# A change to a kernel

A Trainium2 kernel in raw Bass. Each change is traced through the code before it is run; then its result is given, and at the end why.

## The inputs

From the reference program:

~~~python
kernel_name = 'mk_xattn_ffn_d2_seqx_r8_9327f2'
~~~

The reference program's inputs, by name, type and shape:

~~~text
x: float32 [128, 64, 128]
ctx_1024: float32 [128, 64, 128]
L0_xattn_Wq: float32 [128, 128]
L0_xattn_bq: float32 [128]
L0_xattn_Wo: float32 [128, 128]
L0_xattn_bo: float32 [128]
L0_ffn_centroids: float32 [64, 128]
L0_ffn_expert_biases: float32 [64]
L0_ffn_Ws_up: float32 [128, 64]
L0_ffn_Ws_down: float32 [64, 128]
L0_ffn_W_up: float32 [64, 128, 64]
L0_ffn_W_down: float32 [64, 64, 128]
L1_xattn_Wq: float32 [128, 128]
L1_xattn_bq: float32 [128]
L1_xattn_Wk: float32 [128, 128]
L1_xattn_bk: float32 [128]
L1_xattn_Wv: float32 [128, 128]
L1_xattn_bv: float32 [128]
L1_xattn_Wo: float32 [128, 128]
L1_xattn_bo: float32 [128]
L1_ffn_weight: float32 [128, 128]
L1_ffn_ln_gamma: float32 [128]
L1_ffn_ln_beta: float32 [128]
~~~

## The kernel

This version passes the check below. Parts that the changes do not touch are left out, as marked.

~~~python
from contextlib import ExitStack
import numpy as np
import concourse.bass as bass
from concourse import mybir
F32 = mybir.dt.float32
F32R = mybir.dt.float32r
BF16 = mybir.dt.bfloat16
F16 = mybir.dt.float16
I32 = mybir.dt.int32
ALU = mybir.AluOpType
ACT = mybir.ActivationFunctionType
AX = mybir.AxisListType
P = 128
S = 64
D = 128
TILES = 64
H = 16
HD = D // H
E = 64
FH = 64
PAIRS = E // 2 + 1
# ... lines 22 to 24 left out
BIG = 1e10
# ... lines 26 to 46 left out
    def step(t, r):
        for stage, lag in stages:
            if live(t, lag, count):
                stage(t - lag, (r - lag) % 4)
    return step
def attention(nc, cst, dram, x, ctxT, x_res, raw, held, norms, routing, sem, n_tiles=TILES):
    peeled = 16
    pieces = n_tiles // 4 - peeled // 4
    piece = PAIRS * P // pieces
    with ExitStack() as mem:
        def sb(name, shape, dt=F32):
            return mem.enter_context(nc.sbuf_tensor(name, shape, dt))
        def psum(name, shape, dt=F32):
            return mem.enter_context(nc.psum_tensor(name, shape, dt))
        st = sb("a_stats", [P, 2, 6])
        mv = sb("a_mv", [P, 2, 2])
        ve = sb("a_ve", [P, 2, 1])
        rstd = sb("a_rstd", [P, 2, 1])
        xn = sb("a_xn", [P, 2, D])
        xcT = sb("xcT", [P, 4, 2, P])
        qkT = sb("qkT", [P, 2, 2, 2, S])
        kx = sb("kx", [P, 2, 2, 4, S])
        vx = sb("vx", [P, 4, 8, 2, 2, 9])
        prob = sb("prob", [P, 2, H, S])
        pT = sb("pT", [P, 2, 8, P])
        mx = sb("mx", [P, 2, H])
# ... lines 73 to 85 stand in the diff
        wabs = sb("s_wabs", [P, 1])
        wrec = sb("s_wrec", [P, 1])
        pj = psum("pj", [P, 4, P])
        pt_in = pj[:, 3, :]
        pj_aff = pj[:, 0:2, :].rearrange("p a (b e) -> p (a b) e", e=E)
        ps = psum("ps", [P, 4, 512])[:, :, 0:4 * S].rearrange("p g (h k) -> p g h k", k=S)
        ppT = psum("ppT", [P, 8, P])
        pob = psum("pob", [P, 512])
        po = pob[:, 0:144].rearrange("p (h d) -> p h d", d=9)
        po_turned = pob[:, 144:272]
        po_out = pob[:, 272:400]
        p_beta = pob[:, 400:401]
        p_bias = pob[0:3, 144:272]
        loaded = [sem(f"a_loaded{r}") for r in range(4)]
        stats = sem("a_stats_done")
        mean_var = sem("a_mean_var")
        rstd_done = sem("a_rstd_done")
        normed = sem("a_normed")
        biased = sem("a_biased")
        turned = sem("a_turned")
        turned_out = sem("a_turned_out")
        projected = sem("a_projected")
        qk_out = sem("a_qk_out")
        v_out = sem("a_v_out")
        keys = sem("a_keys")
        scored = sem("a_scored")
# ... lines 112 to 117 left out
        recip = sem("a_recip")
        scaled = sem("a_scaled")
        o_turned = sem("a_o_turned")
        o_out = sem("a_o_out")
        wo_done = sem("a_wo_done")
        added = sem("a_added")
        preset = sem("a_preset")
        raw_padded = sem("a_raw_padded")
        raw_landed = sem("a_raw_landed")
        high = sem("a_high")
        idle = {e: sem(f"a_idle_{e}") for e in ("dve", "sp", "pool")}
        first_landed = sem("s_first_landed")
        second_landed = sem("s_second_landed")
        weights_landed = sem("s_weights_landed")
        tables_landed = sem("s_tables_landed")
        preset_dve = sem("s_preset_dve")
        masked = sem("s_masked")
        broadcast = sem("s_broadcast")
        bias_made = sem("s_bias_made")
        bias_out = sem("s_bias_out")
        w_turned = sem("s_w_turned")
        w_out = sem("s_w_out")
        w_summed = sem("s_w_summed")
        w_chain = sem("s_w_chain")
        raw_read = sem("a_raw_read")
        o_bias_made = sem("s_o_bias_made")
        o_bias_out = sem("s_o_bias_out")
# ... lines 145 to 152 stand in the diff
        tables += [(cst[name][:], dram[name]) for name in ("dft", "idft_corr", "idft_conv")]
        tables += [(cst[name][:], dram[name].unsqueeze(1)) for name in ("ln_gamma", "ln_beta")]
        tables += [(braw[:, k, :], dram[name].unsqueeze(0).to_broadcast([3, D])) for k, name in ((0, "bq1"), (1, "bk1"))]
        def by_group(t):
            return t.rearrange("p (g h) -> p g h", h=4)
        with nc.Block() as block:
            @block.sync
            def _(sp):
                def step(t, r):
                    if not live(t, 0, n_tiles):
                        return
                    wait_apart(sp, projected, t - 3, idle["sp"])
                    wait_apart(sp, stats, 2 * (t - 3), idle["sp"])
                    sp.dma_start(x_res[:, bass.ds(t, 1), :], x[bass.ds(t, 1)].rearrange("a p d -> p a d")).then_inc(loaded[r], 16)
                    sp.dma_start(xcT[:, r, 1, :], ctxT[:, bass.ds(t * P, P)]).then_inc(loaded[r], 16)
                    if isinstance(t, int) and t == 3:
                        with nc.allow_non_contiguous_dma("biases by column, 128 words each"):
                            for dst, src in late_weights:
                                sp.dma_start(dst, src).then_inc(weights_landed, 16)
                    if isinstance(t, int) and t == 4:
                        with nc.allow_non_contiguous_dma("biases by column, 128 words each"):
                            for dst, src in tables:
                                sp.dma_start(dst, src).then_inc(tables_landed, 16)
                    if isinstance(t, int) and t in weight_loads:
                        at_least(sp, raw_padded, 1)
                        for dst, src in weight_loads[t]:
                            sp.dma_start(dst, src).then_inc(raw_landed, 16)
                def up_rows(q):
                    return (raw[:, 0, 16 * q * FH:16 * (q + 1) * FH].rearrange("p (e f) -> p e f", f=FH),
                            dram["W_up"][16 * q:16 * (q + 1)].rearrange("e d f -> d e f"))
                def down_rows(k, q):
                    return (raw[64 * k:64 * k + 64, 1, 16 * q * P:16 * (q + 1) * P].rearrange("f (j d) -> f j d", d=D),
                            dram["W_down"].rearrange("(j k) f d -> k f j d", k=2)[k][:, 16 * q:16 * (q + 1)])
                weight_loads = {
                    5: [up_rows(0)], 6: [up_rows(1)], 7: [up_rows(2)], 8: [up_rows(3)],
                    9: [down_rows(0, 0)], 10: [down_rows(1, 0)], 11: [down_rows(0, 1)], 12: [down_rows(1, 1)],
                    13: [(raw[:, 0, E // 2 * P:E // 2 * P + FH], dram["Ws_up"]), (raw[0:FH, 1, E // 2 * P:], dram["Ws_down"])],
# ... lines 190 to 195 left out
            def _(dve):
# ... lines 197 to 207 left out
                                            rstd[:, r % 2, :], ALU.subtract, ALU.mult).then_inc(normed, 1)
                def row_max(t, r):
                    at_least(dve, scored, t + 1)
                    nc.vector.tensor_reduce(by_group(mx[:, r % 2, :]), ps, AX.X, ALU.max).then_inc(maxed, 1)
                def shift(t, r):
                    at_least(dve, maxed, t + 1)
                    at_least(dve, p_turned, t - 1)
                    nc.vector.tensor_tensor(prob[:, r % 2].rearrange("p (g h) k -> p g h k", h=4), ps,
                                            by_group(mx[:, r % 2, :]).unsqueeze(3).to_broadcast([P, 4, 4, S]),
                                            ALU.subtract).then_inc(shifted, 1)
                def invert_sum(t, r):
                    at_least(dve, weighed, t + 1)
                    nc.vector.reciprocal(rden[:, r % 2, :], po[:, :, 8]).then_inc(recip, 1)
                def scale_out(t, r):
                    at_least(dve, recip, t + 1)
                    at_least(dve, o_turned, t - 1)
                    nc.vector.tensor_tensor(o[:, r % 2], po[:, :, 0:8], rden[:, r % 2, :].unsqueeze(2).to_broadcast([P, H, HD]),
                                            ALU.mult).then_inc(scaled, 1)
                def add_out(t, r):
                    at_least(dve, wo_done, t + 1)
                    at_least(dve, biased, t + 1)
                    nc.vector.tensor_tensor(x_res[:, bass.ds(t, 1), :], x_res[:, bass.ds(t, 1), :], po_out.unsqueeze(1),
                                            ALU.add).then_inc(added, 1)
                order = ((stats_of, 0), (invert_sum, 5), (aggregate, 0), (scale_out, 5), (shift, 3), (norm, 0),
                         (add_out, 5), (row_max, 2))
                turn = in_order(order, n_tiles)
# ... lines 234 to 242 stand in the diff
                        nc.vector.tensor_copy(cst["centT"][:], ppT[:, 1, 0:E]).then_inc(bias_out, 1)
                        dve.wait_ge(weights_landed, 16 * len(late_weights))
                        nc.vector.tensor_reduce(wabs[:], wt_raw, AX.X, ALU.add, apply_absolute_value=True).then_inc(w_chain, 1)
                    if isinstance(t, int) and t == 4:
                        dve.wait_ge(w_turned, 1)
                        nc.vector.tensor_copy(cst["w1T"][:], ppT[:, 4:8, :]).then_inc(w_out, 1)
                        dve.wait_ge(w_summed, 1)
                        nc.vector.tensor_scalar(cst["beta"][:], p_beta, 1.0 / (D * D), None, ALU.mult).then_inc(w_chain, 1)
                        dve.wait_ge(w_chain, 2)
                        nc.vector.tensor_scalar(wrec[:], cst["beta"][:], 1e-5, None, ALU.add).then_inc(w_chain, 1)
                        dve.wait_ge(o_bias_made, 1)
                        nc.vector.tensor_copy(braw[:, 2:4, :], p_bias.unsqueeze(1).to_broadcast([3, 2, D])).then_inc(o_bias_out, 1)
                    turn(t, r)
                    if isinstance(t, int) and t == 4:
                        dve.wait_ge(w_chain, 3)
                        nc.vector.reciprocal(wabs[:], wrec[:]).then_inc(w_chain, 1)
                    if isinstance(t, int) and t == 5:
                        dve.wait_ge(w_chain, 4)
                        nc.vector.tensor_scalar(cst["wt"][:], wt_raw, wabs[:], 1.5 * 2 ** 23, ALU.mult, ALU.add).then_inc(w_chain, 1)
                    if isinstance(t, int) and t == 6:
                        dve.wait_ge(w_chain, 5)
                        nc.vector.tensor_scalar(cst["wt"][:], cst["wt"][:], 1.5 * 2 ** 23, 1.0, ALU.subtract, ALU.min).then_inc(w_chain, 1)
                    if isinstance(t, int) and t == 7:
                        dve.wait_ge(w_chain, 6)
                        nc.vector.tensor_scalar(cst["wt"][:], cst["wt"][:], -1.0, None, ALU.max)
                    if isinstance(t, int) and t == 9:
# ... lines 269 to 292 left out
                nc.vector.memset(cst["mhalf"][:], -0.5)
                nc.vector.memset(cst["ones"][:], 1.0).then_inc(preset_dve, 1)
# ... lines 295 to 301 left out
            def _(pool):
                nc.gpsimd.memset(raw[:, :, E // 2 * P:], 0.0).then_inc(raw_padded, 1)
# ... lines 304 to 308 left out
                def expand(t, k):
                    at_least(pool, qk_out, t + 1)
                    at_least(pool, scored, t - 1)
                    nc.gpsimd.tensor_tensor(kx[:, k], qkT[:, k, 1].unsqueeze(2).to_broadcast([P, 2, 4, S]),
                                            cst["hmask"][:].unsqueeze(1).unsqueeze(3).to_broadcast([P, 2, 4, S]),
                                            ALU.mult).then_inc(keys, 1)
                def low_part(t, k):
                    cols = bass.ds((t // 4 - peeled // 4) * piece, piece)
                    wait_apart(pool, high, t // 2 + k + 1, idle["pool"])
                    nc.gpsimd.tensor_tensor(cst[("wul", "wdl")[k]][:, cols], raw[:, k, cols],
                                            cst[("wuh", "wdh")[k]][:, cols].bitcast(F32), ALU.subtract).then_inc(raw_read, 1)
                def step(t, r):
                    if isinstance(t, int) and t == 0:
                        pool.wait_ge(preset_dve, 1)
                    if isinstance(t, int) and t == 2:
                        pool.wait_ge(second_landed, 16 * len(second))
# ... lines 325 to 328 left out
                    if live(t, 0, n_tiles):
# ... lines 330 to 333 left out
                        nc.gpsimd.tensor_tensor(rstd[:, r % 2, :], ve[:, r % 2, :], cst["mhalf"][:], ALU.pow).then_inc(rstd_done, 1)
                    if live(t, 4, n_tiles):
                        at_least(pool, normed, t - 3)
                        nc.gpsimd.tensor_tensor(x_res[:, bass.ds(t - 4, 1), :], x_res[:, bass.ds(t - 4, 1), :],
                                                cst["boe"][:].unsqueeze(1), ALU.add).then_inc(biased, 1)
                    if isinstance(t, int) and t in bias_parts:
                        bias_parts[t]()
                    if isinstance(t, int) and t == 12:
                        norms.norm(pool, x_res, cst["mhalf"], 0, idle["pool"])
                    if not isinstance(t, int) and r % 2 == 1:
                        low_part(t - r, r // 2)
                def part(level):
                    return cst["ident"][0:3, level:level + 1]
                def bias_high():
                    pool.wait_ge(tables_landed, 16 * len(tables))
                    pool.wait_ge(o_bias_out, 1)
                    nc.gpsimd.tensor_scalar(braw[:, 0:2, :], braw[:, 0:2, :], float(S), None, ALU.mult).then_inc(parts, 1)
                    pool.wait_ge(parts, 1)
                    nc.gpsimd.tensor_copy(bpart[:], braw).then_inc(parts, 1)
                def bias_rest():
                    pool.wait_ge(parts, 2)
                    nc.gpsimd.tensor_tensor(braw, braw, bpart[:], ALU.subtract).then_inc(parts, 1)
                    nc.gpsimd.tensor_scalar(cst["bias3"][0:3], bpart[:], part(0), None, ALU.mult).then_inc(parts, 1)
                def bias_middle():
                    pool.wait_ge(parts, 4)
                    nc.gpsimd.tensor_copy(bpart[:], braw).then_inc(parts, 1)
                    pool.wait_ge(parts, 5)
                    nc.gpsimd.tensor_tensor(braw, braw, bpart[:], ALU.subtract).then_inc(parts, 1)
# ... lines 362 to 366 left out
                def bias_low():
                    pool.wait_ge(parts, 8)
                    nc.gpsimd.tensor_scalar(bpart[:], braw, part(2), None, ALU.mult).then_inc(parts, 1)
# ... lines 370 to 376 left out
                norms.norm(pool, x_res, cst["mhalf"], 1, idle["pool"])
            @block.scalar
            def _(act):
                with nc.allow_non_contiguous_dma("biases by column, 128 words each"):
                    for dst, src in first:
                        act.dma_start(dst, src).then_inc(first_landed, 16)
                    for dst, src in second:
                        act.dma_start(dst, src).then_inc(second_landed, 16)
                act.wait_ge(first_landed, 16 * len(first))
                def probs_out(t, r):
                    at_least(act, p_turned, t + 1)
                    at_least(act, weighed, t - 1)
                    nc.scalar.copy(pT[:, r % 2], ppT[:]).then_inc(p_out, 1)
# ... lines 390 to 397 left out
                def qk_copy(t, r):
                    at_least(act, projected, t + 1)
                    at_least(act, scored, t - 1)
                    nc.scalar.activation(qkT[:, r % 2].rearrange("p i b q -> p i (b q)"), pj[:, 0:2, :], ACT.Identity,
                                         bias=cst["bqc"][:]).then_inc(qk_out, 1)
# ... lines 403 to 409 left out
                                                 pj[64 * b:64 * b + 64, 2, :].rearrange("p (a c d) -> p a c d", c=2, d=8)[:, :, d, :])
                    ins.then_inc(v_out, 1)
                def exponent(t, r):
                    at_least(act, shifted, t + 1)
                    nc.scalar.activation(prob[:, r % 2], prob[:, r % 2], ACT.Exp).then_inc(exped, 1)
                act.sem_inc(high, peeled // 2)
                def high_part(t, k):
                    if isinstance(t, int) or k % 2:
                        return
                    if k == 0:
                        at_least(act, raw_landed, 16 * 10)
                    cols = bass.ds(((t - k) // 4 - peeled // 4) * piece, piece)
                    nc.scalar.copy(cst[("wuh", "wdh")[k // 2]][:, cols], raw[:, k // 2, cols]).then_inc(high, 1)
                def route(t, r):
                    if isinstance(t, int) and t == n_tiles - 4:
                        act.wait_ge(raw_read, n_tiles // 2 - peeled // 2)
                        routing.turned_copy(act, pj, 0)
                        routing.high_part(act, pj, 0)
                    if isinstance(t, int) and t == n_tiles - 3:
                        routing.affinities_out(act, pj_aff, 0)
                order = ((turned_copy, 1), (o_copy, 5), (probs_out, 4), (exponent, 3), (qk_copy, 1), (v_copy, 1), (high_part, 0),
                         (route, 5))
                pipeline(act, n_tiles, peeled, 4, in_order(order, n_tiles))
                routing.gates_copy(act, pj, 0)
            @block.tensor
            def _(pe):
# ... lines 436 to 444 stand in the diff
                            ins = nc.tensor.matmul(ps[64 * b:64 * b + 64, g], qkT[rows, r % 2, 0, b], kx[rows, r % 2, b],
                                                   start=False, stop=True)
                    ins.then_inc(scored, 1)
                def turn_probs(t, r):
                    at_least(pe, exped, t + 1)
                    at_least(pe, p_out, t)
                    for j in range(4):
                        nc.tensor.transpose(ppT[:, j, :], prob[:, r % 2, 2 * j:2 * j + 2].rearrange("p a k -> p (a k)"),
                                            cst["ident"][:])
                def turn_probs_on(t, r):
                    for j in range(4, 8):
                        ins = nc.tensor.transpose(ppT[:, j, :], prob[:, r % 2, 2 * j:2 * j + 2].rearrange("p a k -> p (a k)"),
                                                  cst["ident"][:])
                    ins.then_inc(p_turned, 1)
                def turn_in(t, r):
                    at_least(pe, normed, t + 1)
                    at_least(pe, v_out, t)
                    nc.tensor.transpose(pt_in, xn[:, r % 2, :], cst["ident"][:]).then_inc(turned, 1)
                def turn_o(t, r):
                    at_least(pe, scaled, t + 1)
                    nc.tensor.transpose(po_turned, o[:, r % 2].rearrange("p h d -> p (h d)"), cst["ident"][:]).then_inc(o_turned, 1)
                def project(t, r):
                    at_least(pe, turned_out, t + 1)
                    at_least(pe, loaded[r % 4], (t // 4) * 32 + 32 if isinstance(t, int) else (t - r % 4) * 8 + 32)
                    nc.tensor.matmul(pj[:, 0:2, :], cst["Wq"][:], xcT[:, r % 4], start=True, stop=True)
                    nc.tensor.matmul(pj[:, 2, :], xcT[:, r % 4, 1, :], cst["Wq"][:], start=True, stop=True).then_inc(projected, 1)
                def weigh(t, r):
                    at_least(pe, p_out, t + 1)
                    at_least(pe, v_out, t + 1)
                    at_least(pe, added, t)
                    for j in range(8):
                        for b in range(2):
                            q = slice(64 * b, 64 * b + 64)
                            ins = nc.tensor.matmul(po[q, 2 * j:2 * j + 2, :], pT[:, r % 2, j, q], vx[:, r % 4, j, b], start=True, stop=True)
                    ins.then_inc(weighed, 1)
                def out_project(t, r):
                    at_least(pe, o_out, t + 1)
                    nc.tensor.matmul(po_out, oT[:, r % 2], cst["Wo"][:], start=True, stop=True).then_inc(wo_done, 1)
                def route(t, r):
                    if isinstance(t, int) and t == n_tiles - 4:
                        pe.wait_ge(v_out, n_tiles)
                        routing.turn_in(pe, pj, 0)
                    if isinstance(t, int) and t == n_tiles - 3:
                        routing.affinities(pe, pj_aff, 0)
                order = ((weigh, 5), (turn_probs, 4), (turn_in, 1), (turn_probs_on, 4), (turn_o, 5), (project, 1), (route, 5),
                         (out_project, 5), (scores, 2))
                turn = in_order(order, n_tiles)
                def step(t, r):
                    if isinstance(t, int) and t == 0:
                        pe.wait_ge(first_landed, 16 * len(first))
                    if isinstance(t, int) and t == 2:
# ... lines 496 to 504 stand in the diff
                        for k in range(4):
                            ins = nc.tensor.transpose(ppT[:, 4 + k, :], w1[:, k, :], cst["ident"][:])
                        ins.then_inc(w_turned, 1)
                    if isinstance(t, int) and t == 4:
                        pe.wait_ge(w_chain, 1)
                        nc.tensor.matmul(p_beta, cst["ones"][:], wabs[:], start=True, stop=True).then_inc(w_summed, 1)
                        pe.wait_ge(bias_out, 1)
                        pe.wait_ge(w_out, 1)
                        pe.wait_ge(w_chain, 2)
                        nc.tensor.matmul(p_bias, bv1col[:].to_broadcast([P, 3]), cst["w1T"][:, 3, :], start=True, stop=False)
                        nc.tensor.matmul(p_bias, cst["ones"][0:1, 0:3], bo1row[:], start=False, stop=True).then_inc(o_bias_made, 1)
                    if isinstance(t, int) and t == 5:
                        pe.wait_ge(o_bias_out, 1)
                    turn(t, r)
                pipeline(pe, n_tiles, peeled, 4, step)
                routing.turn_gates(pe, pj, 0)
class ChunkNorm:
    def __init__(self, nc, mem, sem):
        self.nc = nc
        sb = lambda name, shape: mem.enter_context(nc.sbuf_tensor(name, shape, F32))
        self.st = sb("r_st", [P, 4, 6])
        self.mv = sb("r_mv", [P, 4, 2])
        self.ve = sb("r_ve", [P, 4])
        self.rstd = sb("r_rstd", [P, 4])
        self.xc = sb("r_xc", [P, 4, D])
        self.xn = sb("r_xn", [P, 4, D])
# ... lines 531 to 543 left out
    def norm(self, pool, x_res, half, c, idle):
# ... lines 545 to 548 left out
        ops.tensor_tensor(self.rstd[:], self.ve[:], half[:].to_broadcast([P, 4]), ALU.pow).then_inc(self.rstd_done, 1)
        ops.tensor_tensor(self.xc[:], x_res[:, bass.ds(c * 4, 4), :], self.mv[:, :, 0:1].to_broadcast([P, 4, D]),
# ... lines 551 to 553 left out
        ops.tensor_tensor(self.xn[:], self.xc[:], self.rstd[:].unsqueeze(2).to_broadcast([P, 4, D]), ALU.mult).then_inc(self.normed, 1)
class Routing:
    def __init__(self, nc, mem, sem, cst, raw, norms):
        self.nc, self.cst, self.norms = nc, cst, norms
        spare = raw.rearrange("p a c -> p (a c)")
        taken = [0]
        def carve(shape):
            n = int(np.prod(shape))
# ... lines 562 to 570 left out
        self.aff = carve([4, E])
        self.th = carve([4, E])
        self.biased = carve([4, E])
        self.m8 = carve([4, TOP])
        self.rep = carve([4, E])
        self.chosen = carve([4, E])
        self.uv = carve([2, 4, E])
        self.den = carve([4, E])
        self.gate = carve([4, E])
        self.w_all = carve([4, E])
        self.w_top = carve([4, E])
# ... lines 582 to 584 left out
        self.cw = carve([4, E])
        self.cwF = carve([4, P])[0:E]
        self.gt = [carve([2, 512]) for k in range(4)]
        assert taken[0] <= 2 * PAIRS * P
        self.scratch = nc.dram_tensor("gates_scratch", (3, E, 512), F32, kind="Internal").ap()
# ... lines 590 to 609 left out
    def turn_in(self, pe, pt, c):
        at_least(pe, self.norms.normed, c + 1)
        at_least(pe, self.g_out, c)
        for j in range(4):
            ins = self.nc.tensor.transpose(pt[:, j, :], self.norms.xn[:, j, :], self.cst["ident"][:])
# ... lines 615 to 635 left out
    def ends(self, eng, ops, name, c):
        wait_apart(eng, self.aff_out, c + 1, self.idle[name])
        ops.tensor_tensor(self.biased, self.aff, self.cst["eb"][:].unsqueeze(1).to_broadcast([P, 4, E]),
# ... lines 639 to 683 left out
    def gates_of(self, eng, ops, name, c):
        wait_apart(eng, self.normaliser, c + 1, self.idle[name])
        ops.tensor_tensor(self.cw, self.w_top, self.wrec.unsqueeze(2).to_broadcast([P, 4, E]), ALU.mult).then_inc(self.gates, 1)
    def turn_gates(self, pe, pt, c):
        wait_apart(pe, self.gates, c + 1, self.idle["pe"])
        wait_apart(pe, self.aff_out, c + 1, self.idle["pe"])
        for j in range(4):
            ins = self.nc.tensor.transpose(pt[0:E, j, :], self.cw[:, j, :], self.cst["ident"][:])
        ins.then_inc(self.g_turned, 1)
    def gates_copy(self, act, pt, c):
        at_least(act, self.g_turned, c + 1)
        at_least(act, self.stored, 16 * c)
        self.nc.scalar.copy(self.cwF, pt[0:E]).then_inc(self.g_out, 1)
# ... lines 697 to 699 left out
def experts(nc, cst, x_res, norms, routing, entry, y_mean, y_rstd, sem, chunks=TILES // 4):
    GROUPS = (PAIRS + 1) // 2
# ... lines 702 to 705 left out
    with ExitStack() as mem:
        def sb(name, shape, dt=F32):
            return mem.enter_context(nc.sbuf_tensor(name, shape, dt))
        def psum(name, shape, dt=F32):
            return mem.enter_context(nc.psum_tensor(name, shape, dt))
# ... lines 711 to 718 left out
        py = psum("e_py", [P, 512])
        pt = psum("e_pt", [P, 4, P])
        pt_aff = pt[:, 0:2, :].rearrange("p a (b e) -> p (a b) e", e=E)
# ... lines 722 to 757 left out
        with nc.Block() as block:
            @block.gpsimd
            def _(pool):
# ... lines 761 to 763 left out
                def y_root(c):
                    after(y_stats, 2 * c + 2)
                    nc.gpsimd.tensor_scalar(y_ve[:], y_mv[:, :, 1:2], 1e-5, None, ALU.add).then_inc(y_eps, 1)
                    nc.gpsimd.tensor_tensor(y_mean[:, bass.ds(c * 4, 4)], y_mv[:, :, 0], cst["ones"][:, 0:4],
                                            ALU.mult).then_inc(y_rooted, 1)
                    after(y_eps, c + 1)
                    nc.gpsimd.tensor_tensor(y_rstd[:, bass.ds(c * 4, 4)], y_ve[:, :, 0], cst["mhalf"][:].to_broadcast([P, 4]),
                                            ALU.pow).then_inc(y_rooted, 1)
                def norm(c):
                    routing.await_turned(pool, c - 1)
                    norms.norm(pool, x_res, cst["mhalf"], c, idle["pool"])
# ... lines 775 to 809 left out
            def _(sp):
                def step(n, r, chunk):
# ... lines 812 to 820 left out
                    rows = scratch[(r // GROUPS) % 3, 4 * i:4 * i + 4].rearrange("(j e) t -> e j t", e=2)
                    for e in range(2):
                        sp.dma_start(gt[i % SPREAD][64 * e:64 * e + 64], rows[e].unsqueeze(0).to_broadcast([FH, 2, 512])).then_inc(
# ... lines 824 to 935 left out
            def _(pe):
                def turn_out(c):
                    at_least(pe, y_out, c + 1)
                    for j in range(4):
                        ins = nc.tensor.transpose(pt[:, j, :], yT[:, j * P:(j + 1) * P], cst["ident"][:])
                    ins.then_inc(y_turned, 1)
                def up(n, i, k, b):
                    for j in range(1 if i == FULL else 2):
                        w = slice((2 * i + j) * P, (2 * i + j) * P + P)
# ... lines 945 to 948 left out
                def down(n, i, k, c):
                    pairs = [(j, slice((2 * i + j) * P, (2 * i + j) * P + P)) for j in range(1 if i == FULL else 2)]
# ... lines 951 to 985 left out
def dft_tables():
    f = np.concatenate([np.arange(S // 2 + 1), np.arange(1, S // 2)])
    second = np.arange(S) > S // 2
    angle = 2 * np.pi * np.outer(f, np.arange(S)) / S
    cos, sin = np.cos(angle), np.sin(angle)
    weight = np.where((f == 0) | (f == S // 2), 1.0, 2.0)[:, None] / S
    sign = np.where(second, -1.0, 1.0)[:, None]
    alone = ((f == 0) | (f == S // 2))[:, None]
    rows = lambda m: np.kron(np.eye(2), m).reshape(2, S, P).transpose(1, 0, 2).reshape(P, P)
    cols = lambda m: rows(m).T
    return {
        "dft": np.concatenate([cols(np.where(second[:, None], -sin, cos)), cols(np.where(second[:, None], cos, -sin))], 1),
        "idft_corr": np.concatenate([rows(np.where(alone, 0.0, weight * sign * sin)), rows(weight * cos)], 1) / HD,
        "idft_conv": np.concatenate([rows(weight * sign * cos), rows(-weight * sin)], 1),
    }
class Entry:
    def __init__(self, nc, held, ctx, sem):
        self.nc, self.ctx = nc, ctx
        self.cin = held[:, 0:1024].rearrange("p (r j d) -> p r j d", r=4, j=2)
        self.xn = held[:, 1024:1536].rearrange("p (r j d) -> p r j d", r=2, j=2)
        self.yT = held[:, 1536:2048]
# ... lines 1007 to 1016 left out
def tail(nc, cst, entry, x_res, y_mean, y_rstd, xnT, amax, sem):
# ... lines 1018 to 1021 left out
    EXT = S + TOP - DELAYS
    LAST = slice(TILES - 4, TILES)
    cin, xn = entry.cin, entry.xn
    with ExitStack() as mem:
        def sb(name, shape, dt=F32):
            return mem.enter_context(nc.sbuf_tensor(name, shape, dt))
        def psum(name, shape):
            return mem.enter_context(nc.psum_tensor(name, shape, F32))
        xf = sb("l_xf", [P, 2, 2, 2, P + S])
        qkv = sb("l_qkv", [P, SLOTS, 2, 4, D])
        pp = sb("l_pp", [P, 2, 2, 2, D])
        sums = sb("l_sums", [P, 2, 2, G * H])
# ... lines 1034 to 1036 left out
        e = sb("l_e", [P, 2, S])
        w = sb("l_w", [P, 2, S])
# ... lines 1039 to 1042 left out
        rr = sb("l_rr", [P, 2, 2, 2, D])
# ... lines 1044 to 1048 left out
        zn = sb("l_zn", [P, 2, 2, D])
# ... lines 1050 to 1053 left out
        pq = [psum(f"l_pq{i}", [P, 4, D]) for i in range(2)]
        po = psum("l_po", [P, 2, P])
        py = psum("l_py", [P, 2, D])
# ... lines 1057 to 1100 left out
        def gated(eng, n, i):
            slot, k = n % SLOTS, n % 4
            return eng.tensor_tensor(rr[:, n % 2, i].rearrange("p j (h d) -> p j h d", d=HD),
                                     qkv[:, slot, :, 3, :].rearrange("p j (h d) -> p j h d", d=HD),
                                     cf[:, (n // 4) % 2, i, 2 * k:2 * k + 2, :].unsqueeze(3).to_broadcast([P, 2, H, HD]), ALU.mult)
        with nc.Block() as block:
# ... lines 1107 to 1112 left out
            def _(pool):
                for s in range(STEPS):
# ... lines 1115 to 1125 left out
                    if on(s, 11):
# ... lines 1127 to 1131 left out
                        nc.gpsimd.tensor_tensor(rstd[:, n % 2], ve[:, n % 2], cst["mhalf"][:].to_broadcast([P, 2]),
                                                ALU.pow).then_inc(rooted, 1)
                    if on(s, 2):
# ... lines 1135 to 1137 left out
                        nc.gpsimd.tensor_tensor(pp[:, n % 2], qkv[:, n % SLOTS, :, 1, :].unsqueeze(1).to_broadcast([P, 2, 2, D]),
                                                qkv[:, n % SLOTS, :, 0:4:2, :].rearrange("p j c d -> p c j d"),
                                                ALU.mult).then_inc(products, 1)
                    if s == 6:
                        pool.wait_ge(y_stats, 2)
                        nc.gpsimd.tensor_scalar(y_ve[:], y_mv[:, :, 1], 1e-5, None, ALU.add).then_inc(y_rooted, 1)
                        nc.gpsimd.tensor_tensor(y_mean[:, LAST], y_mv[:, :, 0], cst["ones"][:, 0:4], ALU.mult).then_inc(y_rooted, 1)
                        pool.wait_ge(y_rooted, 2)
                        nc.gpsimd.tensor_tensor(y_rstd[:, LAST], y_ve[:], cst["mhalf"][:].to_broadcast([P, 4]),
                                                ALU.pow).then_inc(y_rooted, 1)
            @block.vector
            def _(dve):
                def choose(g):
                    dve.wait_ge(marked, g + 1)
                    at_least(dve, w_turned, g)
                    nc.vector.tensor_tensor(w[:], rep[:, :, 0:S], ext[:, :, 0:S], ALU.not_equal).then_inc(chosen, 1)
# ... lines 1154 to 1163 left out
                def scale(g):
                    dve.wait_ge(recip, g + 1)
                    nc.vector.tensor_tensor(w[:], w[:], wrec[:].unsqueeze(2).to_broadcast([P, 2, S]), ALU.mult).then_inc(weights, 1)
# ... lines 1167 to 1171 left out
                def shift(g):
                    dve.wait_ge(top, g + 1)
                    nc.vector.tensor_tensor(e[:], ext[:, :, 0:S], m8[:, :, TOP - DELAYS:TOP - DELAYS + 1].to_broadcast([P, 2, S]),
# ... lines 1175 to 1180 left out
                nc.vector.memset(ext[:, :, S:], SENTINEL).then_inc(preset, 1)
                for s in range(STEPS):
# ... lines 1183 to 1208 left out
                    if on(s, 3):
# ... lines 1210 to 1212 left out
                        cols = slice(2 * H * (n % 4), 2 * H * (n % 4) + 2 * H)
# ... lines 1214 to 1255 left out
            def _(act):
                for s in range(STEPS):
# ... lines 1258 to 1269 left out
                    if on(s, 1):
# ... lines 1271 to 1274 left out
                        nc.scalar.copy(xf[:, n % 2, :, 1, P:], pf[n % 2][:, :, 1, 0:S]).then_inc(f_out, 1)
# ... lines 1276 to 1295 left out
                    if g is not None:
# ... lines 1297 to 1300 left out
                        nc.scalar.copy(ext[:, :, 0:S], pc.rearrange("p (b d) -> p b d", b=2)).then_inc(ext_out, 1)
            @block.tensor
            def _(pe):
                for s in range(STEPS):
# ... lines 1305 to 1314 left out
                    if on(s, 2):
                        n = s - 2
                        pe.wait_ge(f_out, n + 1)
                        for j in range(2):
# ... lines 1319 to 1321 left out
                            k_swapped = xf[:, n % 2, j, 1, S:S + P]
# ... lines 1323 to 1336 left out
                    if s == 1:
                        for j in range(4):
                            ins = nc.tensor.transpose(pd[:, j, :], entry.yT[:, j * P:(j + 1) * P], cst["ident"][:])
# ... lines 1340 to 1349 left out
                    if g is not None:
                        pe.wait_ge(weights, g + 1)
                        at_least(pe, w_out, g)
                        nc.tensor.transpose(pw, w[:].rearrange("p b d -> p (b d)"), cst["ident"][:]).then_inc(w_turned, 1)
                    if on(s, 13):
# ... lines 1355 to 1357 left out
                        for j in range(2):
                            ins = nc.tensor.transpose(pt[:, j, :], zn[:, n % 2, j, :], cst["ident"][:])
# ... lines 1360 to 1376 left out
def ternary(nc, cst, x_res, xnT, amax, out, sem, chunks=TILES // 4):
    with ExitStack() as mem:
        def sb(name, shape, dt=F32):
            return mem.enter_context(nc.sbuf_tensor(name, shape, dt))
# ... lines 1381 to 1384 left out
        res = sb("t_res", [P, 4, 4, D])
        pg = mem.enter_context(nc.psum_tensor("t_pg", [P, 512], F32))
        py = [mem.enter_context(nc.psum_tensor(f"t_py{i}", [P, 4, P], F32)) for i in range(2)]
# ... lines 1388 to 1394 left out
        with nc.Block() as block:
            @block.vector
            def _(dve):
# ... lines 1398 to 1401 left out
                edge = float(np.float32(QB - 1e-5)) / QB
# ... lines 1403 to 1410 left out
                    at_least(dve, multiplied, c + 1)
                    at_least(dve, stored[k], c // 4 * 16 if isinstance(c, int) else (c - k) * 4)
                    nc.vector.scalar_tensor_tensor(res[:, k].rearrange("p j d -> p (j d)"), py[k % 2][:].rearrange("p j d -> p (j d)"),
                                                   cst["beta"][:], x_res[:, bass.ds(c * 4, 4), :].rearrange("p j d -> p (j d)"),
                                                   ALU.mult, ALU.add).then_inc(summed, 1)
                pipeline(dve, chunks, 5, 4, in_order(((clip, 0), (sum_up, 1)), chunks))
            @block.tensor
            def _(pe):
                pe.wait_ge(chain, 1)
                nc.tensor.transpose(pg[0:1, 0:P], gcol[:], cst["ident"][:]).then_inc(across, 1)
                pe.wait_ge(chain, 2)
                nc.tensor.matmul(pg[:, P:P + 1], cst["ones"][0:1, :], grow[:], start=True, stop=True).then_inc(across, 1)
                def multiply(c, k):
                    at_least(pe, clipped, c + 1)
                    at_least(pe, summed, c - 1)
                    for j in range(4):
                        ins = nc.tensor.matmul(py[k % 2][:, j, :], xq[:, k % 2, j, :], cst["wt"][:], start=True, stop=True)
                    ins.then_inc(multiplied, 1)
                pipeline(pe, chunks, 5, 4, in_order(((multiply, 0),), chunks))
            @block.sync
            def _(sp):
                def store(c, k):
                    wait_apart(sp, summed, c + 1, idle["sp"])
                    sp.dma_start(out[bass.ds(c * 4, 4)].rearrange("j p d -> p j d"), res[:, k]).then_inc(stored[k], 16)
                pipeline(sp, chunks, 5, 4, in_order(((store, 1),), chunks))
                for q in stored:
# ... lines 1437 to 1447 stand in the diff
    with ExitStack() as mem:
        def sb(name, shape, dt=F32):
            return mem.enter_context(nc.sbuf_tensor(name, shape, dt))
# ... lines 1451 to 1458 stand in the diff
            "dft": ([P, 2 * P], F32), "idft_corr": ([P, 2 * P], F32), "idft_conv": ([P, 2 * P], F32),
            "ln_gamma": ([D, 1], F32), "ln_beta": ([D, 1], F32), "beta": ([P, 1], F32), "wt": ([D, D], F32),
        }
        cst = {name: sb(name, shape, dt) for name, (shape, dt) in shapes.items()}
        x_res = sb("x_res", [P, TILES + 8, D])
        rows = "(t p) s d -> t (p s) d"
        x = d["x"].rearrange(rows, p=2)
        ctx = d["ctx"].rearrange(rows, p=2)
        y_mean = sb("y_mean", [P, TILES])
        y_rstd = sb("y_rstd", [P, TILES])
        held = sb("held", [P, 2048])
        entry = Entry(nc, held, ctx, sem)
        with ExitStack() as ffn:
            for name in ("wuh", "wul", "wdh", "wdl"):
                cst[name] = ffn.enter_context(nc.sbuf_tensor(name, [P, PAIRS * P], F32R))
            raw = ffn.enter_context(nc.sbuf_tensor("raw", [P, 2, PAIRS * P], F32))
            norms = ChunkNorm(nc, ffn, sem)
            routing = Routing(nc, ffn, sem, cst, raw, norms)
            attention(nc, cst, d, x, d["ctxT"], x_res, raw, held, norms, routing, sem)
            experts(nc, cst, x_res, norms, routing, entry, y_mean, y_rstd, sem)
        xnT2 = sb("xnT2", [P, TILES * P])
        amax = sb("amax", [P, TILES // 2])
        tail(nc, cst, entry, x_res, y_mean, y_rstd, xnT2, amax, sem)
        ternary(nc, cst, x_res, xnT2, amax, out.rearrange(rows, p=2), sem)
_NAMES = {
    "x": "x", "ctx": "ctx_1024", "Wq": "L0_xattn_Wq", "bq": "L0_xattn_bq", "Wo": "L0_xattn_Wo", "bo": "L0_xattn_bo",
    "centroids": "L0_ffn_centroids", "eb": "L0_ffn_expert_biases", "Ws_up": "L0_ffn_Ws_up", "Ws_down": "L0_ffn_Ws_down",
# ... lines 1486 to 1490 left out
def kernel(**inputs):
# ... lines 1492 to 1495 left out
    for short, name in _NAMES.items():
        a = np.ascontiguousarray(inputs[name])
        arrays[f"in_{name}_dram"] = a
        d[short] = nc.dram_tensor(f"in_{name}_dram", a.shape, mybir.dt.from_np(a.dtype), kind="ExternalInput").ap()
    a = np.ascontiguousarray(np.transpose(inputs["ctx_1024"], (2, 0, 1)).reshape(D, TILES * P))
# ... lines 1501 to 1505 left out
    out = nc.dram_tensor("out_0_dram", (2 * TILES, S, D), F32, kind="ExternalOutput").ap()
# ... lines 1507 to 1509 left out
~~~

## The check

Each version is built for the chip and then run in the instruction-level simulator with its race detector on. The run must end, and the outputs must be finite and agree with the reference within bounds. A version can fail by a data race, a semaphore race, a deadlock, NaN or inf, wrong values, a read of memory that it has not written, or a refusal by the build. The simulator fills memory that was never written with NaN and refuses most reads of bytes that still belong to an earlier tile.

## Change 1, to the kernel above

~~~diff
--- before.py
+++ after.py
@@ -73,13 +73,13 @@
         rden = sb("rden", [P, 2, H])
         o = sb("o", [P, 2, H, HD])
         oT = sb("oT", [P, 2, P])
-        bqB = sb("s_bqB", [P, P])
         borow = sb("s_borow", [1, P])
-        cent = sb("s_cent", [E, D])
+        cent = raw[0:E, 0, 0:D]
         w1 = held[:, 0:512].rearrange("p (k d) -> p k d", k=4)
-        mask_raw = held[:, 512:896]
-        wt_raw = held[:, 896:1024]
-        braw = held[0:3, 1024:1536].rearrange("p (k d) -> p k d", k=4)
+        mask_raw = held[:, 512:1280]
+        wt_raw = held[:, 1280:1408]
+        bqB = held[:, 1920:2048]
+        braw = held[0:3, 1408:1920].rearrange("p (k d) -> p k d", k=4)
         bo1row = sb("s_bo1row", [1, D])
         bv1col = sb("s_bv1col", [P, 1])
         bpart = sb("s_bpart", [3, 4, D], BF16)
@@ -145,8 +145,8 @@
         spread_bv = sem("s_spread_bv")
         parts = sem("s_parts")
         first = [(cst["ident"][:], dram["ident"]), (cst["Wq"][:], dram["Wq"]), (cst["bqc"][:], dram["bq"].unsqueeze(1))]
-        second = [(cst["hmask"][:], dram["hmask"]), (mask_raw[:, P:], dram["maskk"]), (mask_raw[:, 0:P], dram["maskq"]),
-                  (cst["Wo"][:], dram["Wo"]), (borow[:], dram["bo"].unsqueeze(0)), (cent[:], dram["centroids"])]
+        second = [(cst["hmask"][:], dram["hmask"]), (mask_raw[:, 2 * P:], dram["maskk"]), (mask_raw[:, 0:2 * P], dram["maskq"]),
+                  (cst["Wo"][:], dram["Wo"]), (borow[:], dram["bo"].unsqueeze(0)), (cent, dram["centroids"])]
         late_weights = [(w1[:, k, :], dram[name]) for k, name in enumerate(("Wq1", "Wk1", "Wv1", "Wo1"))] + [
             (wt_raw, dram["wt"]), (bo1row[:], dram["bo1"].unsqueeze(0)), (bv1col[:], dram["bv1"].unsqueeze(1))]
         tables = [(cst["eb"][:], dram["eb"].unsqueeze(0).to_broadcast([P, E]))]
@@ -234,9 +234,9 @@
                 def step(t, r):
                     if isinstance(t, int) and t == 1:
                         dve.wait_ge(second_landed, 16 * len(second))
-                        nc.vector.tensor_copy(cst["maskq"][:], mask_raw[:, 0:P])
-                        nc.vector.tensor_copy(cst["maskk"][:], mask_raw[:, P:]).then_inc(masked, 1)
-                        nc.vector.tensor_copy(bqB[:], cst["bqc"][:].to_broadcast([P, P])).then_inc(broadcast, 1)
+                        nc.vector.tensor_copy(cst["maskq"][:].rearrange("p a q -> p (a q)"), mask_raw[:, 0:2 * P])
+                        nc.vector.tensor_copy(cst["maskk"][:].rearrange("p a k -> p (a k)"), mask_raw[:, 2 * P:]).then_inc(masked, 1)
+                        nc.vector.tensor_copy(bqB, cst["bqc"][:].to_broadcast([P, P])).then_inc(broadcast, 1)
                     if isinstance(t, int) and t == 3:
                         dve.wait_ge(bias_made, 1)
                         nc.vector.tensor_copy(cst["boe"][:], ppT[:, 0, :])
@@ -436,9 +436,11 @@
                 def scores(t, r):
                     at_least(pe, shifted, t)
                     at_least(pe, keys, t + 1)
-                    for g in range(4):
-                        rows = slice(64 * (g // 2), 64 * (g // 2) + 64)
-                        nc.tensor.matmul(ps[:, g], cst["maskq"][rows, :], cst["maskk"][rows, :], start=True, stop=False)
+                    for half in range(2):
+                        for g in range(4):
+                            rows = slice(32 * g, 32 * g + 32)
+                            nc.tensor.matmul(ps[:, g], cst["maskq"][rows, half, :], cst["maskk"][rows, half, :],
+                                             start=(half == 0), stop=False)
                     for g in range(4):
                         rows = slice(32 * g, 32 * g + 32)
                         for b in range(2):
@@ -496,9 +498,9 @@
                         pe.wait_ge(second_landed, 16 * len(second))
                         pe.wait_ge(broadcast, 1)
                         pe.wait_ge(preset_dve, 1)
-                        nc.tensor.matmul(ppT[:, 0, :], bqB[:], cst["Wo"][:], start=True, stop=False)
+                        nc.tensor.matmul(ppT[:, 0, :], bqB, cst["Wo"][:], start=True, stop=False)
                         nc.tensor.matmul(ppT[:, 0, :], cst["ones"][0:1, :], borow[:], start=False, stop=True)
-                        nc.tensor.transpose(ppT[:, 1, 0:E], cent[:], cst["ident"][0:E, 0:E]).then_inc(bias_made, 1)
+                        nc.tensor.transpose(ppT[:, 1, 0:E], cent, cst["ident"][0:E, 0:E]).then_inc(bias_made, 1)
                         pe.wait_ge(masked, 1)
                     if isinstance(t, int) and t == 3:
                         pe.wait_ge(weights_landed, 16 * len(late_weights))
@@ -1437,11 +1439,12 @@
                     sp.wait_ge(q, 16 * (chunks // 4))
 def host_tables():
     r = np.arange(S)
+    by_rows = lambda m: np.tile(m.reshape(2, 32, -1).transpose(1, 0, 2).reshape(32, -1), (4, 1))
     return {
         "ident": np.eye(P, dtype=np.float32),
         "hmask": (np.kron(np.ones((4, 1)), np.kron(np.eye(4), np.ones((HD, 1)))) * float(HD) ** -0.5).astype(np.float32),
-        "maskq": np.tile(np.where(r[:, None] > r[None, :], -BIG, 0.0), (2, 2)).astype(np.float32),
-        "maskk": np.tile(np.eye(S), (2, 4)).astype(np.float32),
+        "maskq": by_rows(np.tile(np.where(r[:, None] > r[None, :], -BIG, 0.0), (1, 2))).astype(np.float32),
+        "maskk": by_rows(np.tile(np.eye(S), (1, 4))).astype(np.float32),
         **{k: v.astype(np.float32) for k, v in dft_tables().items()},
     }
 def two_layers(nc, d, out):
@@ -1451,8 +1454,8 @@
         def sem(name):
             return mem.enter_context(nc.semaphore(name))
         shapes = {
-            "ident": ([P, P], F32), "hmask": ([P, 4], F32), "maskq": ([P, P], BF16),
-            "maskk": ([P, 4 * S], BF16), "ones": ([P, P], F32), "mhalf": ([P, 1], F32),
+            "ident": ([P, P], F32), "hmask": ([P, 4], F32), "maskq": ([P, 2, P], BF16),
+            "maskk": ([P, 2, 4 * S], BF16), "ones": ([P, P], F32), "mhalf": ([P, 1], F32),
             "Wq": ([D, D], F32), "Wo": ([D, D], F32), "bqc": ([P, 1], F32), "boe": ([P, D], F32),
             "centT": ([D, E], F32), "eb": ([P, E], F32),
             "w1T": ([D, 4, D], F32), "bias3": ([P, 4, D], BF16), "first_rows": ([P, P], BF16), "ones3": ([P, P], BF16),
~~~

### Trace

1. The hunks in order.
 - Hunk 1: `bqB` becomes `held[:, 1920:2048]`. `cent` becomes `raw[0:E, 0, 0:D]`. `mask_raw` grows to `held[:, 512:1280]`, `wt_raw` moves to 1280:1408, `braw` to rows 0:3 of 1408:1920.
 - Hunk 2: the mask DMAs split at column 2P; the `cent` DMA target is an AP.
 - Hunk 3: the DVE mask copies widen to 256 and 512 columns; `bqB` is written as an AP.
 - Hunk 4: `scores` issues eight mask matmuls with K=32 instead of four with K=64, into the same `ps` banks.
 - Hunk 5: the PE bias matmul and the centroid transpose use the new APs.
 - Hunk 6: `by_rows` reshapes the host masks.
 - Hunk 7: `maskq` is [P, 2, P] and `maskk` is [P, 2, 4S], both BF16.

2. Layout of `held`, 2048 columns. `w1` takes 0:512, `mask_raw` 512:1280 (768 = 256 + 512), `wt_raw` 1280:1408 (128), `braw` 1408:1920 (512 = 4 × 128), `bqB` 1920:2048 (128). There is no overlap, and the last column is exactly 2048. `mask_raw[:, 2 * P:]` is 512 wide and `mask_raw[:, 0:2 * P]` is 256 wide. So the late weights at t=3 and the tables at t=4 cannot hit a mask or `bqB`.

3. Does `Entry` touch `held` while attention still uses it? `yT` is 1536:2048, now shared with `braw` and `bqB`. `attention` does not receive `entry`, which goes to `experts` and `tail`, in blocks that follow. The last printed use of `bqB` is at PE step 2, and `braw` is used only in the early bias steps. The old layout already shared `w1` with `cin` and `braw` with `xn`, so the new sharing crosses the same block boundary. Nothing printed reaches across it.

4. Host tables against DMA shapes. For `maskq`, `m` is [64, 128]; reshape gives [2, 32, 128], transpose [32, 2, 128], reshape [32, 256], tile [128, 256]. For `maskk`, `m` is [64, 256] and the result is [128, 512]. These match the destinations of 256 and 512 columns. The DRAM declaration of the tables is left out. The entry at partition p and half h is `m[32*h + p%32]`, in column order half-major. The DVE view `"p a q -> p (a q)"` keeps that order, so `cst["maskq"][p, h, q] = m[32h + p%32, q]`.

5. Does the mask product stay the same? For bank g, half 0 contributes the sum over r = 0..31 of maskq[r, q] · maskk[r, k], and half 1 contributes r = 32..63. With the identity in `maskk`, key k picks row r = k once, giving -BIG where k > q and 0 elsewhere. The example k=40, q=10 comes from half 1, partition 32g+8: -BIG. The example k=5, q=10 gives 0 from both halves. The old K=64 product gave the same, since its two copies at rows 0 and 64 served g//2. Query column q and q+64 both see the 64-wide mask through the tile (1, 2), so both batches are covered.

6. The accumulation group in `ps`. The tensor is [P, 4, 512] fp32, one 2 KiB bank for each g. The order is: half 0, g = 0..3 with `start=True`; half 1, g = 0..3 with `start=False`; then `qkT`/`kx` per g and b with `start=False`. The Trainium skill's PSUM page says a start-flagged matmul clears the bits of its bank over the quadrants written. Each bank gets exactly one such matmul, over all 128 partitions, and no other group in that bank follows until the next tile. `start=(half == 0)` is True only for the first write of each bank. The second half therefore adds, and the score matmuls on 64b..64b+63 add as well.

7. Do different row tiles write one bank at once? The PSUM page warns that writes from different row tiles of one tiling mode into one bank × quadrant collide. In the new code bank g is written with partitions 32g..32g+31 by half 0, half 1 and both score matmuls. All four use row group g, so one bank sees one row group only. Adjacent matmuls g and g+1 use different row groups but different banks. The old version used 64-row masks followed by 32-row scores in one bank; the new one is stricter. Suspicion closed by `rows = slice(32 * g, 32 * g + 32)` in both loops.

8. Operand legality. K=32 starts at 0, 32, 64 or 96, the positions that the TensorE page lists; `qkT[rows, ...]` already starts there. Both mask operands share partitions and are BF16. The output is [P, 4, 64] = 256 columns, within one bank, and the moving operand is [32, 256]. Stationary `maskq[rows, half, :]` is [32, 128].

9. Mask readiness. DVE step 1 waits `second_landed` at 96 (six DMAs, list length unchanged), copies `maskq`, then `maskk` with `masked` + 1. PE waits `masked` ≥ 1 at t=2, before `turn`, and `scores` has lag 2, so tile 0 is the first use. The DVE queue is strict FIFO, and the increment still sits on the second of the two copies. `maskq` carries no increment of its own, and its write has no later DVE writer. `bqB` follows with `broadcast`, which PE waits on before its matmul.

10. `cent` inside `raw`. Writer: the ACT-queue DMA into rows 0..63, columns 0..127 of plane 0. Reader: the PE transpose at t=2, after `pe.wait_ge(second_landed, 16 * len(second))`. Could the Pool memset hit it? `raw[:, :, E // 2 * P:]` starts at column 4096, so the two are disjoint.

11. Could a weight load overwrite `cent` before the transpose? `up_rows(0)` writes `raw[:, 0, 0:1024]` at SP t=5. Earlier in that step SP runs `wait_apart(sp, projected, t - 3, ...)`, hence 2; the body of `wait_apart` is left out, but its arguments name that count. `projected` reaches 2 with `project` of tile 1, lag 1, at PE step 2. In that step the centroid transpose is issued before `turn(t, r)`. The TensorE page states that matmuls start and complete in program order, so the second `projected` increment follows the transpose. The write at t=5 is ordered after the read, and through `second_landed` after the `cent` DMA.

12. Later users of columns 0..127. `high_part` waits `raw_landed` at 160, by which time the weights are there. `low_part` follows `high`. `Routing` carves `raw` only after `raw_read`. None reads the centroids there.

13. Syntax of the moved names. `cent` and `bqB` are APs, and every printed use drops `[:]`: DMA list, DVE copy, matmul, transpose. The transpose input is [64, 128] with identity [64, 64] into `ppT[:, 1, 0:E]`, unchanged.

14. Space. Attention loses 512 B (`s_bqB`) and 512 B (`s_cent`) and gains 256 B (`maskq`) and 512 B (`maskk`), a net decrease of 256 B. In `experts`, `tail` and `ternary` the constants add 768 B; their totals cannot be formed, because allocations are left out. The growth is small.

15. Weighing. The mask algebra, accumulation flags, row groups and `held` partition all hold. The riskiest new access is `cent` in `raw`, closed by `wait_apart(sp, projected, t - 3, idle["sp"])` at t=5 with the PE order of step 2. The remaining doubt is 768 B in later phases and unseen lines. The forecast is a pass.

Verdict before the run: it passes the check (chance of passing: 90 in 100).

### Result

The version passed the check. It also gave the right result on a Trainium2 chip.

## Why change 1 passed

A near version failed with a data race:

~~~text
PsumBankConflict: PSUM bank conflict (core 0): PE WRITE(ps) and the earlier PE WRITE(ps) both use PSUM bank 1, partitions 0-31, and nothing orders them: the earlier instruction is PE instruction #10 and engine PE is only synchronized with PE instructions through #7. PSUM collision: two Tensor Engine matmuls from different row tiles (stationary operands at SBUF partitions 0 and 32, tiling mode 32x128) write the same PSUM bank quadrant (partitions 0-127 and 0-127) without ordering. The PE array runs different row tiles of one tiling mode concurrently; on trn2 this is NRT error 1004 (PSUM_COLLISION) at 4 or more fp32 columns per matmul and silently wrong sums at 1-2 columns.
[cut]
~~~

From that version to this one (the hunks that bear on the fault; 4 others are left out):

~~~diff
--- before.py
+++ after.py
@@ -439,6 +439,7 @@
                     for half in range(2):
                         for g in range(4):
-                            rows = slice(32 * (g ^ half), 32 * (g ^ half) + 32)
-                            nc.tensor.matmul(ps[:, g], cst["maskq"][rows, :], cst["maskk"][rows, :], start=(half == 0), stop=False)
+                            rows = slice(32 * g, 32 * g + 32)
+                            nc.tensor.matmul(ps[:, g], cst["maskq"][rows, half, :], cst["maskk"][rows, half, :],
+                                             start=(half == 0), stop=False)
                     for g in range(4):
                         rows = slice(32 * g, 32 * g + 32)
@@ -1439,9 +1440,10 @@
 def host_tables():
     r = np.arange(S)
+    by_rows = lambda m: np.tile(m.reshape(2, 32, -1).transpose(1, 0, 2).reshape(32, -1), (4, 1))
     return {
         "ident": np.eye(P, dtype=np.float32),
         "hmask": (np.kron(np.ones((4, 1)), np.kron(np.eye(4), np.ones((HD, 1)))) * float(HD) ** -0.5).astype(np.float32),
-        "maskq": np.tile(np.where(r[:, None] > r[None, :], -BIG, 0.0), (2, 2)).astype(np.float32),
-        "maskk": np.tile(np.eye(S), (2, 4)).astype(np.float32),
+        "maskq": by_rows(np.tile(np.where(r[:, None] > r[None, :], -BIG, 0.0), (1, 2))).astype(np.float32),
+        "maskk": by_rows(np.tile(np.eye(S), (1, 4))).astype(np.float32),
         **{k: v.astype(np.float32) for k, v in dft_tables().items()},
     }
@@ -1453,6 +1455,6 @@
             return mem.enter_context(nc.semaphore(name))
         shapes = {
-            "ident": ([P, P], F32), "hmask": ([P, 4], F32), "maskq": ([P, P], BF16),
-            "maskk": ([P, 4 * S], BF16), "ones": ([P, P], F32), "mhalf": ([P, 1], F32),
+            "ident": ([P, P], F32), "hmask": ([P, 4], F32), "maskq": ([P, 2, P], BF16),
+            "maskk": ([P, 2, 4 * S], BF16), "ones": ([P, P], F32), "mhalf": ([P, 1], F32),
             "Wq": ([D, D], F32), "Wo": ([D, D], F32), "bqc": ([P, 1], F32), "boe": ([P, D], F32),
             "centT": ([D, E], F32), "eb": ([P, E], F32),
~~~

The place most easily broken is the mask accumulation in `scores`. Each `ps[:, g]` is 256 of the 512 fp32 columns of a 2 KiB bank of its own, written by two mask matmuls and then by two score matmuls.

The line `rows = slice(32 * g, 32 * g + 32)` stands in both loops, so all four writes to one bank use one row tile. Matmuls on other row tiles go to other banks.

The near version used `32 * (g ^ half)`. For g=0 that is partition 0 in half 0 and partition 32 in half 1, both into `ps[:, 0]`. For g=1 it is 32, then 0. The message names stationary operands at SBUF partitions 0 and 32, both writing PSUM bank 1. Likely that is g=0, since `pj` fills one bank before `ps`, but the message does not name g.

The rule comes from the message and the Trainium skill's PSUM page: row tiles of one tiling mode run concurrently and must not write one bank quadrant unordered. Choosing the mask half by a free index, `[rows, half, :]`, with `by_rows` repeating both halves in every 32-row group, keeps the sum intact without changing row tile.

The trace in hindsight. The forecast was right, and step 7 decided it: it asked whether different row tiles write one bank and closed that with the matching `rows` lines. Step 5 shows that the reordered tables still give the same mask.

Step 2's columns end at 2048, step 9's count is six DMAs and 96, and step 14's net is 256 B less in attention and 768 B more later; all recount correctly.

Step 11 rested on the left-out body of `wait_apart`, step 4 on the left-out DRAM declaration, and step 14 could form no later total. The pass settles these for this build and simulation; the chip run also gave the right result.

To carry over. When a PSUM accumulation is split into 32-row matmuls, list the stationary start partition of every write to each bank. Different row tiles of one tiling mode must not meet in a bank quadrant without ordering.
